# A change to a kernel

A Trainium2 kernel in Tile for eight cores. Each change is traced through the code before it is run; then its result is given, and at the end why.

## The inputs

From the reference program:

~~~python
kernel_name = 'mk_early_fusion_d1_tok_img2048_r4_0b6e7c'
~~~

The reference program's inputs, by name, type and shape, before any split over the cores:

~~~text
x: bfloat16 [8, 256, 64, 2]
txt: bfloat16 [8, 128, 512]
L0_tok_log_dt: bfloat16 [256]
L0_tok_B_ri: bfloat16 [256, 64, 2]
L0_tok_inv_A_real: bfloat16 [256, 64]
L0_tok_A_imag: bfloat16 [256, 64]
L0_attn_Wq: bfloat16 [512, 512]
L0_attn_Wk: bfloat16 [128, 512]
L0_attn_Wv: bfloat16 [128, 512]
L0_attn_Wo: bfloat16 [512, 512]
L0_ffn_gate_w: bfloat16 [64, 512]
L0_ffn_w_gate: bfloat16 [64, 512, 352]
L0_ffn_w_up: bfloat16 [64, 512, 352]
L0_ffn_w_down: bfloat16 [64, 352, 512]
L0_ffn_sw_gate: bfloat16 [512, 704]
L0_ffn_sw_up: bfloat16 [512, 704]
L0_ffn_sw_down: bfloat16 [704, 512]
~~~

## The kernel

This version passes the check below. Parts that the changes do not touch are left out, as marked.

~~~python
import numpy as np
import concourse.bass as bass
from concourse import mybir
F32 = mybir.dt.float32
F16 = mybir.dt.float16
BF = mybir.dt.bfloat16
ALU = mybir.AluOpType
ACT = mybir.ActivationFunctionType
AX = mybir.AxisListType
ET = mybir.EngineType
GROUPS = [list(range(8))]
ALL = ("core_a", "core_b", "hbm")
def input_shard_spec():
    return {
        "x": (None, ALL, None, None),
        "txt": (ALL, None, None),
        "L0_tok_log_dt": (ALL,),
        "L0_tok_B_ri": (ALL, None, None),
        "L0_tok_inv_A_real": (ALL, None),
        "L0_tok_A_imag": (ALL, None),
        "L0_ffn_w_gate": (ALL, None, None),
        "L0_ffn_w_up": (ALL, None, None),
        "L0_ffn_w_down": (ALL, None, None),
    }
def _bf16(a):
    import ml_dtypes
    return np.ascontiguousarray(a).astype(ml_dtypes.bfloat16)
def _consts():
    c = {}
    sx = np.zeros((128, 2, 4, 16), np.float32)
    for b in range(4):
        for h in range(32):
            sx[b * 32 + h, h // 16, b, h % 16] = 1
    c["cb"] = _bf16(np.concatenate([np.eye(128), sx.reshape(128, 128)], 1))
    inv = 1.0 / 10000.0 ** (np.arange(0, 32, 2, dtype=np.float32) / 32)
    fr = np.arange(384, dtype=np.float32)[:, None] * inv[None, :].astype(np.float32)
    emb = np.concatenate([fr, fr], -1)
    cos, sin = np.cos(emb).T, np.sin(emb).T.copy()
    sin[:16] *= -1
    c["rope"] = np.concatenate([np.tile(cos, (4, 1)), np.tile(sin, (4, 1))], 1).astype(np.float32)
    s1 = np.tile(np.arange(1, 65), 8)
    off = np.zeros((128, 64), np.float32)
    for r in range(8):
        for r2 in range(r + 1, 8):
            for e in range(8):
                off[r * 8 + e, r2 * 8 + e] = 1
    c["ch"] = np.concatenate([np.eye(128), np.tile(s1, (128, 1)), off], 1).astype(np.float16)
    c["ind"] = np.repeat(np.eye(8)[:, None, :], 128, 1).astype(np.float32)
    return c
def kernel(tc, ins, outs):
    nc = tc.nc
    out = outs[0]
    V, A, P, T, S = nc.vector, nc.scalar, nc.gpsimd, nc.tensor, nc.sync
    C = {k: nc.inline_tensor(v, name="c_" + k) for k, v in _consts().items()}
    base_d = nc.dram_tensor("base_d", [8, 128, 1536], BF)
    mo_d = [nc.dram_tensor("mo_d%d" % i, [16, 3072], BF) for i in range(4)]
    a2a_h = nc.dram_tensor("a2a_h", [8, 8, 2, 1024], F16)
    with tc.sbuf_pool(name="sb", bufs=1) as sb, tc.sbuf_pool(name="wk", bufs=2) as wk, \
            tc.manual_schedule(engines={ET.SP, ET.PE, ET.DVE, ET.Activation}):
        ps_cm = tc.psum_pool(name="ps", bufs=1)
        ps = ps_cm.__enter__()
        def mm_ps(dt=F32, shape=(128, 512)):
            return ps.tile(list(shape), dt, name="mm", tag="mm", bufs=2)
        def s_ps():
            return ps.tile([128, 512], F32, name="sp", tag="sp", bufs=2)
        def big_ps(dt=F32, shape=(128, 2, 512)):
            return ps.tile(list(shape), dt, name="big", tag="big", bufs=2)
        ew_cm = tc.sbuf_pool(name="ew", bufs=1)
        ew = ew_cm.__enter__()
        par = ew.tile([32, 257], BF, name="par")
        S.dma_start(out=par[:, 0:64], in_=ins["L0_tok_inv_A_real"][:, :])
        S.dma_start(out=par[:, 256:257], in_=ins["L0_tok_log_dt"][:].rearrange("(h o) -> h o", o=1))
        S.dma_start(out=par[:, 64:128], in_=ins["L0_tok_A_imag"][:, :])
        S.dma_start(out=par[:, 128:256], in_=ins["L0_tok_B_ri"][:, :, :].rearrange("h n r -> h (n r)"))
        cb = sb.tile([128, 256], BF, name="cb")
        A.dma_start(out=cb[:], in_=C["cb"][:, :])
        idb = cb[:, 0:128]
        sx = cb[:, 128:256].rearrange("p (t f) -> p t f", t=2)
        xin = ew.tile([128, 2, 128], BF, name="xin")
        A.dma_start(out=xin[:], in_=ins["x"][:, :, :, :].rearrange("(t b) h n r -> t (b h) (n r)", t=2).rearrange("t p f -> p t f"))
        txt = sb.tile([128, 512], BF, name="txt")
        S.dma_start(out=txt[:], in_=ins["txt"][:, :, :].rearrange("o p f -> (o p) f"))
        wq = ew.tile([128, 4, 512], BF, name="wq")
        S.dma_start(out=wq[:], in_=ins["L0_attn_Wq"][:, :].rearrange("(c p) h -> p c h", p=128))
        wk_ = ew.tile([128, 512], BF, name="wk_")
        S.dma_start(out=wk_[:], in_=ins["L0_attn_Wk"][:, :])
        ch = sb.tile([128, 704], F16, name="ch")
        S.dma_start(out=ch[:], in_=C["ch"][:, :])
        id16 = ch[:, 0:128]
        iota = ch[:, 128:640].rearrange("p (t f) -> p t f", t=8)
        offm = ch[0:64, 640:704]
        wv = ew.tile([128, 512], BF, name="wv")
        S.dma_start(out=wv[:], in_=ins["L0_attn_Wv"][:, :])
        gw = ew.tile([64, 512], BF, name="gw")
        S.dma_start(out=gw[:], in_=ins["L0_ffn_gate_w"][:, :])
        wo = ew.tile([128, 4, 512], BF, name="wo")
        S.dma_start(out=wo[:], in_=ins["L0_attn_Wo"][:, :].rearrange("(c p) h -> p c h", p=128))
        rope = ew.tile([128, 2, 384], F32, name="rope")
        S.dma_start(out=rope[:], in_=C["rope"][:, :].rearrange("p (t f) -> p t f", t=2))
        pid = S.partition_id()
        ind = sb.tile([128, 8], F32, name="ind")
        S.dma_start(out=ind[:], in_=C["ind"][bass.ds(pid, 1), :, :].rearrange("o p f -> (o p) f"))
        swg = sb.tile([128, 4, 704], BF, name="swg")
        swu = sb.tile([128, 4, 704], BF, name="swu")
        swd = sb.tile([128, 6, 512], BF, name="swd")
        wg = sb.tile([128, 8, 4, 352], BF, name="wg")
        wu = sb.tile([128, 8, 4, 352], BF, name="wu")
        wd = sb.tile([128, 8, 3, 512], BF, name="wd")
        x_all = sb.tile([128, 8, 3, 512], F16, name="x_all")
        mgE = sb.tile([64, 768], F16, name="mgE")
        ones16 = sb.tile([128, 128], F16, name="ones16")
        P.memset(ones16[:], 1.0)
        negh = sb.tile([128, 3], F32, name="negh")
        P.memset(negh[:], -0.5)
        sm_cm = tc.sbuf_pool(name="ssm", bufs=1)
        sm_ = sm_cm.__enter__()
        pp = mm_ps()
        for hp in range(2):
            o = slice(64 * hp, 64 * hp + 64)
# ... lines 120 to 126 left out
        for hp in range(2):
# ... lines 128 to 132 left out
        pr = sm_.tile([128, 80], F32, name="pr")
        V.tensor_copy(pr[:], pp[:, 0:80])
        cx = sm_.tile([128, 2, 8, 16], F32, name="cx")
        A.copy(cx[:], ct[:, 0:256].rearrange("p (r b j) -> p r b j", r=2, b=8))
        sm = sm_.tile([128, 16, 16], F32, name="sm")
# ... lines 138 to 140 left out
        wqT = ew.tile([128, 4, 512], BF, name="wqT")
        wqR = ew.tile([128, 4, 512], BF, name="wqR")
        wkT = ew.tile([128, 4, 128], BF, name="wkT")
        wkR = ew.tile([128, 4, 128], BF, name="wkR")
        wvT = ew.tile([128, 4, 128], BF, name="wvT")
        woT = ew.tile([128, 4, 512], BF, name="woT")
        gwT = sb.tile([128, 4, 64], BF, name="gwT")
        def wtrans(src, np_=128):
            p = mm_ps(BF, (128, 4, np_))
            for kc in range(4):
                T.transpose(p[:, kc, :], src[:, kc * 128:(kc + 1) * 128], idb[0:np_, 0:np_])
            return p
        wqv = wqT[:].rearrange("p k (j g d) -> p k j g d", j=4, g=4)
        wqr = wqR[:].rearrange("p k (j g s d) -> p k j g s d", j=4, g=4, s=2)
# ... lines 155 to 164 left out
        p = wtrans(wv[:])
        A.copy(wvT[:], p[:])
        p = wtrans(gw[:], 64)
        A.copy(gwT[:], p[:])
        wop = ew.tile([128, 4, 4, 4, 32], BF, name="wop")
        P.tensor_copy(wop[:], wo[:].rearrange("p c (g j d) -> p c j g d", g=4, j=4))
        for c in range(4):
            p = mm_ps(BF, (128, 4, 128))
            for j in range(4):
                T.transpose(p[:, j, :], wop[:, c, j].rearrange("p g d -> p (g d)"), idb)
            A.copy(woT[:, :, c * 128:(c + 1) * 128], p[:])
        def layernorm(tiles, name, pool, xn=None):
            n = len(tiles)
            st = wk.tile([128, n, 6], F32, name=name + "st")
            mv = wk.tile([128, n, 2], F32, name=name + "mv")
            rs = wk.tile([128, n], F32, name=name + "rs")
            if xn is None:
                xn = pool.tile([128, n, 512], F16, name=name + "xn")
            for i, h in enumerate(tiles):
                V.bn_stats(st[:, i, :], h)
                V.bn_aggr(mv[:, i, :], st[:, i, :])
            V.tensor_scalar(rs[:], mv[:, :, 1], 1e-5, None, ALU.add)
            P.tensor_tensor(rs[:], rs[:], negh[:, 0:n], ALU.pow)
            for i, h in enumerate(tiles):
                V.tensor_scalar(xn[:, i, :], h, mv[:, i, 0:1], rs[:, i:i + 1], ALU.subtract, ALU.mult)
            return xn
        def xtrans(xn, dst, i, ti):
            p = mm_ps(F16, (128, 4, 128))
            for kc in range(4):
                T.transpose(p[:, kc, :], xn[:, i, kc * 128:(kc + 1) * 128], id16)
            A.copy(dst[:, :, ti * 128:(ti + 1) * 128], p[:])
        V.scalar_tensor_tensor(zi, pr[:, 16:32], 0.5, dt_, ALU.mult, ALU.mult)
        V.scalar_tensor_tensor(zn, na, 0.5, dt_, ALU.mult, ALU.mult)
# ... lines 198 to 205 left out
        dd = sm_.tile([128, 9, 2, 16], F32, name="dd")
        V.tensor_tensor(dd[:, 0, 0], z2, inv, ALU.mult)
        V.scalar_tensor_tensor(dd[:, 0, 1], zi, 2.0, inv, ALU.mult, ALU.mult)
        sq = sm_.tile([128, 2, 16], F32, name="sq")
# ... lines 210 to 223 left out
        W = sm_.tile([128, 2, 16, 32], F32, name="W")
        Wh = sm_.tile([128, 2, 16, 64], F16, name="Wh")
        wt1 = sm_.tile([128, 2, 16, 32], F32, name="wt1")
        wt2 = sm_.tile([128, 2, 16, 32], F32, name="wt2")
        cxt = cx[:].rearrange("p r b j -> p r j b")
        def bc(ap, k, n=2):
            return ap.unsqueeze(1).unsqueeze(3).to_broadcast([128, n, 16, k])
        P.tensor_tensor(wt1[:, :, :, 0:8], cxt, bc(fr, 8), ALU.mult)
# ... lines 232 to 240 left out
        Q = sm_.tile([128, 2, 16, 32], F32, name="Q")
        Qh = sm_.tile([128, 2, 16, 64], F16, name="Qh")
        qt1 = sm_.tile([128, 2, 16, 32], F32, name="qt1")
        qt2 = sm_.tile([128, 2, 16, 32], F32, name="qt2")
# ... lines 245 to 254 left out
        A.copy(Qh[:, :, :, 0:32], Q[:])
        A.copy(Wh[:, 0, :, 0:32], W[:, 0])
        A.mul(Wh[:, 1, :, 0:32], W[:, 1], -1.0)
        P.tensor_tensor(wt1[:], W[:], bc(dd[:, 8, 0], 32), ALU.mult)
        V.tensor_tensor(wt2[:], W[:], bc(dd[:, 8, 1], 32), ALU.mult)
        V.tensor_tensor(Wh[:, 0, :, 32:64], wt1[:, 0], wt2[:, 1], ALU.subtract)
        V.scalar_tensor_tensor(Wh[:, 1, :, 32:64], wt1[:, 1], -1.0, wt2[:, 0], ALU.mult, ALU.subtract)
        Y = sm_.tile([128, 1024], F16, name="Y")
        for hp in range(2):
            o = slice(64 * hp, 64 * hp + 64)
            yp = big_ps()
            for jj in range(2):
                for j in range(8 * jj, 8 * jj + 8):
                    dst = yp[o, jj, (j % 8) * 64:(j % 8) * 64 + 64]
                    for r in range(2):
                        T.matmul(dst, Wh[o, r, j, :], Qh[o, r, j, :], start=(r == 0), stop=(r == 1))
                if jj:
                    V.tensor_copy(Y[o, 512:1024], yp[o, 1])
                else:
                    A.copy(Y[o, 0:512], yp[o, 0])
        with tc.collective(replica_groups=GROUPS, shared_outs=[a2a_h[:, :, :, :]], sems=1) as cc:
            inc = cc.remote_dma_broadcast_einops(a2a_h[:, :, :, :], Y[:], remote_sem=cc.sems[0],
                                                 rearrange="R (t a S) f -> S a R t f", sizes={"t": 2, "a": 8})
            cc.wait_inc(cc.sems[0], inc, acquire=[a2a_h[:, :, :, :]])
        sm_cm.__exit__(None, None, None)
        att_cm = tc.sbuf_pool(name="att", bufs=1, reuse_waits="tile")
        att = att_cm.__enter__()
        hs = [att.tile([128, 512], F16, name="hs%d" % i) for i in range(2)]
# ... lines 283 to 285 left out
        S.dma_start(out=swg[:], in_=ins["L0_ffn_sw_gate"][:, :].rearrange("(c p) i -> p c i", p=128))
        S.dma_start(out=swu[:], in_=ins["L0_ffn_sw_up"][:, :].rearrange("(c p) i -> p c i", p=128))
        S.dma_start(out=swd[:, 0:5, :], in_=ins["L0_ffn_sw_down"][0:640, :].rearrange("(c p) i -> p c i", p=128))
        S.dma_start(out=swd[0:64, 5, :], in_=ins["L0_ffn_sw_down"][640:704, :])
        for e in range(8):
# ... lines 291 to 293 left out
            S.dma_start(out=wd[0:96, e, 2], in_=ins["L0_ffn_w_down"][e, 256:352])
        hres = [hs[0][:], hs[1][:], txt[:]]
        xT = att.tile([128, 4, 384], F16, name="xT")
        xnt = layernorm([txt[:]], "lt", att)
        xtrans(xnt, xT, 0, 2)
        for i in range(2):
            xns = layernorm([hres[i]], "ls%d" % i, att)
            xtrans(xns, xT, 0, i)
        qT = att.tile([128, 4, 384], F16, name="qT")
        kT = att.tile([128, 384], F16, name="kT")
        vv = att.tile([128, 3, 4, 33], F16, name="vv")
        P.memset(vv[:], 1.0)
        nmx = att.tile([128, 4, 3, 4, 32], F16, name="nmx")
        P.memset(nmx[:], 0.0)
        negm = att.tile([128, 4, 384], F16, name="negm")
        oT = att.tile([128, 4, 384], F16, name="oT")
        scale = 32.0 ** -0.5
        def proj_rope(dst, w, wr, direct):
# ... lines 312 to 316 left out
            t = att.tile([128, 2, 384], F32, name="rt", bufs=2)
# ... lines 318 to 320 left out
            else:
                A.copy(t[:], a[:, :, 0:384])
                P.tensor_tensor(t[:], t[:], rope[:], ALU.mult)
                P.tensor_tensor(dst, t[:, 0], t[:, 1], ALU.add)
        def proj_q(j):
            proj_rope(qT[:, j, :], wqT[:, :, j * 128:(j + 1) * 128], wqR[:, :, j * 128:(j + 1) * 128], j == 0)
        def proj_v(t):
            p = mm_ps()
            for kc in range(4):
                T.matmul(p[:, 0:128], xT[:, kc, t * 128:(t + 1) * 128], wvT[:, kc, :], start=(kc == 0), stop=(kc == 3))
            A.copy(vv[:, t, :, 0:32], p[:, 0:128].rearrange("p (g d) -> p g d", g=4))
        def s_unit(j, u):
            qt, pr_ = u // 2, u % 2
            for g in (2 * pr_, 2 * pr_ + 1):
                a = s_ps()
                o = slice(32 * g, 32 * g + 32)
                T.matmul(a[:, 0:384], qT[o, j, qt * 128:(qt + 1) * 128], kT[o, :], start=True, stop=True)
                V.tensor_reduce(nmx[:, j, qt, g, 0:1], a[:, 0:384], op=ALU.max, axis=AX.X, negate=True)
        def neg_max(j):
            p = mm_ps(F16, (128, 3, 128))
            for qt in range(3):
                T.transpose(p[:, qt, :], nmx[:, j, qt].rearrange("p g d -> p (g d)"), id16)
            A.copy(negm[:, j, :], p[:].rearrange("p a b -> p (a b)"))
        def e_unit(j, u):
            kt, pr_ = u // 2, 1 - u % 2
            a = big_ps()
            for gg in range(2):
                o = slice(32 * (2 * pr_ + gg), 32 * (2 * pr_ + gg) + 32)
                T.matmul(a[:, gg, 0:384], kT[o, kt * 128:(kt + 1) * 128], qT[o, j, :], start=True, stop=False)
            for gg in range(2):
                o = slice(32 * (2 * pr_ + gg), 32 * (2 * pr_ + gg) + 32)
                T.matmul(a[:, gg, 0:384], ones16[o, :], negm[o, j, :], start=False, stop=True)
            pt = att.tile([128, 2, 384], F16, name="pt", bufs=12)
            A.activation(pt[:], a[:, :, 0:384], ACT.Exp, scale=scale)
            return (kt, pr_), pt
        def att_av(j, pts):
            acc = mm_ps(F32, (128, 3, 4, 33))
            for qt in range(3):
                for g in range(4):
                    for kt in range(3):
                        T.matmul(acc[:, qt, g, :], pts[kt, g // 2][:, g % 2, qt * 128:(qt + 1) * 128], vv[:, kt, g, :],
                                 start=(kt == 0), stop=(kt == 2))
            rc = att.tile([128, 3, 4, 1], F32, name="rc", bufs=2)
            V.reciprocal(rc[:], acc[:, :, :, 32:33])
            on = att.tile([128, 3, 4, 32], F16, name="on", bufs=2)
            V.tensor_tensor(on[:], acc[:, :, :, 0:32], rc[:].to_broadcast([128, 3, 4, 32]), ALU.mult)
            return on
        def att_o(j, on):
            p = mm_ps(F16, (128, 3, 128))
            for qt in range(3):
                T.transpose(p[:, qt, :], on[:, qt].rearrange("p g d -> p (g d)"), id16)
            A.copy(oT[:, j, :], p[:].rearrange("p a b -> p (a b)"))
        proj_rope(kT[:], wkT[:], wkR[:], True)
        proj_q(0)
        for u in range(6):
            s_unit(0, u)
            if u == 1:
                proj_q(1)
            if u >= 3:
                proj_v(u - 3)
        s_unit(1, 0)
        neg_max(0)
        pts, on = [{} for _ in range(4)], [None] * 4
        for j in range(4):
            for u in range(6):
# ... lines 386 to 391 left out
                if j and u == 1:
                    on[j - 1] = att_av(j - 1, pts[j - 1])
                if j and u == 3:
                    att_o(j - 1, on[j - 1])
                if j < 2 and u == 3:
                    proj_q(j + 2)
            if j < 3:
                neg_max(j + 1)
        h2 = sb.tile([128, 3, 512], F32, name="h2")
        ha = big_ps()
        hb = s_ps()
        hp_ = [ha[:, 0, :], ha[:, 1, :], hb[:]]
        for t in range(3):
            for j in range(3):
                T.matmul(hp_[t], oT[:, j, t * 128:(t + 1) * 128], woT[:, j, :], start=(j == 0), stop=False)
        on[3] = att_av(3, pts[3])
        att_o(3, on[3])
        for t in range(3):
            T.matmul(hp_[t], oT[:, 3, t * 128:(t + 1) * 128], woT[:, 3, :], start=False, stop=True)
            V.tensor_tensor(h2[:, t, :], hp_[t], hres[t], ALU.add)
        ps_cm.__exit__(None, None, None)
        att_cm.__exit__(None, None, None)
        ew_cm.__exit__(None, None, None)
        late_cm = tc.sbuf_pool(name="late", bufs=1, reuse_waits="tile")
        late = late_cm.__enter__()
        pl_cm = tc.psum_pool(name="pl", bufs=1, reuse_waits="tile")
        pl = pl_cm.__enter__()
        def mm_ps(dt=F32, shape=(128, 512)):
            return pl.tile(list(shape), dt, name="mml", tag="mml", bufs=4)
        xn2 = late.tile([128, 3, 512], F16, name="xn2")
        xT2 = late.tile([128, 4, 384], F16, name="xT2")
        lgp = mm_ps()
        for t in range(3):
            layernorm([h2[:, t, :]], "l2", late, xn2[:, t:t + 1, :])
            xtrans(xn2, xT2, t, t)
        with tc.collective(replica_groups=GROUPS, shared_outs=[x_all[:]], sems=1, stream="x") as cc:
            inc = cc.remote_dma_broadcast_einops(x_all[:], xn2[:], remote_sem=cc.sems[0], repeat="R p t f -> S p R t f")
            cc.wait_inc(cc.sems[0], inc, acquire=[x_all[:]])
        for t in range(3):
            for kc in range(4):
                T.matmul(lgp[:, t * 64:(t + 1) * 64], xT2[:, kc, t * 128:(t + 1) * 128], gwT[:, kc, :],
                         start=(kc == 0), stop=(kc == 3))
        lg = late.tile([128, 3, 64], F32, name="lg")
        V.tensor_copy(lg[:], lgp[:, 0:192].rearrange("p (t e) -> p t e", t=3))
        mx8 = late.tile([128, 3, 8], F32, name="mx8")
        nm0 = late.tile([128, 3], F32, name="nm0")
        ssum = late.tile([128, 3], F32, name="ssum")
        mg = late.tile([128, 3, 2, 64], F16, name="mg")
        ex = late.tile([128, 3, 64], F32, name="ex")
# ... lines 441 to 447 left out
        for t in range(3):
            V.scalar_tensor_tensor(mg[:, t, 1, :], ex[:, t, :], ssum[:, t:t + 1], mg[:, t, 0, :], ALU.mult, ALU.mult)
        def big_buf(name):
            return late.tile([128, 6, 512], BF, name=name, tag="pe", bufs=3)
        aS = late.tile([128, 6, 384], BF, name="aS")
        base = late.tile([128, 1536], BF, name="base")
        cA = late.tile([64, 8, 8], BF, name="cA")
        c1 = late.tile([64, 8], BF, name="c1")
        P.memset(c1[:], 0.0)
        zero16 = late.tile([128, 8], F16, name="zero16")
        P.memset(zero16[:], 0.0)
        onesf = late.tile([64, 384], F16, name="onesf")
        P.memset(onesf[:], 1.0)
        def shared_up(it):
            n = 128 if it < 5 else 64
            a2 = [mm_ps(), mm_ps()]
            for w, ww in enumerate((swg, swu)):
                for kc in range(4):
                    T.matmul(a2[w][0:n, 0:384], ww[:, kc, it * 128:it * 128 + n], xT2[:, kc, :],
                             start=(kc == 0), stop=(kc == 3))
            sg = late.tile([128, 384], F32, name="sg", bufs=2)
            A.activation(sg[0:n], a2[0][0:n, 0:384], ACT.Silu)
            V.tensor_tensor(aS[0:n, it, :], a2[1][0:n, 0:384], sg[0:n], ALU.mult)
        def shared_down(t):
            p = mm_ps()
            for it in range(6):
                n = 128 if it < 5 else 64
                T.matmul(p[:], aS[0:n, it, t * 128:(t + 1) * 128], swd[0:n, it, :], start=(it == 0), stop=(it == 5))
            V.tensor_tensor(base[:, t * 512:(t + 1) * 512], p[:], h2[:, t, :], ALU.add)
        shared_up(0)
        mgp = mm_ps(F16, (64, 2, 384))
        for w in range(2):
            for t in range(3):
                T.transpose(mgp[:, w, t * 128:(t + 1) * 128], mg[:, t, w, :], id16)
        mgT = late.tile([64, 768], F16, name="mgT")
        V.tensor_copy(mgT[:], mgp[:].rearrange("p a b -> p (a b)"))
        with tc.collective(replica_groups=GROUPS, shared_outs=[mgE[:]], sems=1, stream="m") as cc:
            inc = cc.remote_dma_broadcast_einops(mgE[:], mgT[:], remote_sem=cc.sems[0],
                                                 rearrange="R (S e) f -> S (R e) f", sizes={"e": 8})
            cc.wait_inc(cc.sems[0], inc, acquire=[mgE[:]])
        cnt = mm_ps()
        for t in range(3):
            T.matmul(cnt[0:64, 0:1], mg[:, t, 0, :], ones16[:, 0:1], start=(t == 0), stop=(t == 2))
        V.tensor_scalar(c1[:, 0:1], cnt[0:64, 0:1], 64.0, None, ALU.min)
        for it in range(1, 6):
            shared_up(it)
        inc_ = late.tile([64, 384], F32, name="inc_")
        tot = late.tile([64, 1], F16, name="tot")
        V.tensor_tensor_scan(inc_[:], onesf[:], mgE[:, 0:384], 0.0, ALU.mult, ALU.add)
        V.tensor_copy(tot[:], inc_[:, 383:384])
        shared_down(0)
        op = mm_ps()
        T.matmul(op[0:64, 0:1], offm, tot[:], start=True, stop=True)
        offs = late.tile([64, 1], F32, name="offs")
        V.tensor_copy(offs[:], op[0:64, 0:1])
        pv = late.tile([64, 384], F16, name="pv")
        V.scalar_tensor_tensor(pv[:], inc_[:], offs[:], mgE[:, 0:384], ALU.add, ALU.mult)
        shared_down(1)
        pvp = mm_ps(F16, (128, 2, 3, 64))
        for t in range(3):
            T.transpose(pvp[:, 0, t, :], pv[:, t * 128:(t + 1) * 128], id16[0:64, 0:64])
            T.transpose(pvp[:, 1, t, :], mgE[:, 384 + t * 128:384 + (t + 1) * 128], id16[0:64, 0:64])
        pvT = late.tile([128, 2, 3, 64], F16, name="pvT")
        V.tensor_copy(pvT[:], pvp[:])
        shared_down(2)
        with tc.collective(replica_groups=GROUPS, shared_outs=[base_d[:, :, :], cA[:]], sems=1, stream="b") as cc:
            inc = cc.remote_dma_broadcast_einops(base_d[:, :, :], base[:], remote_sem=cc.sems[0], repeat="R p f -> S R p f")
            inc += cc.remote_dma_broadcast_einops(cA[:], c1[:], remote_sem=cc.sems[0], repeat="R p f -> S p R f")
            cc.wait_inc(cc.sems[0], inc, acquire=[base_d[:, :, :], cA[:]])
        for b in range(4, 8):
            S.dma_start(out=out[b].rearrange("(t p) f -> p t f", p=128),
                        in_=base_d[b].rearrange("p (t f) -> p t f", t=3))
        def moe(hf):
            mb = late.tile([128, 4, 1536], BF, name="mb", tag="mb")
            for r in range(4):
                P.tensor_scalar(mb[:, r, :], base[:], ind[:, 4 * hf + r:4 * hf + r + 1], None, ALU.mult)
            selT = late.tile([128, 12, 4, 128], F16, name="selT", tag="selT")
            X = pl.tile([128, 4, 512], F32, name="X", tag="X", bufs=1)
            gp = mm_ps()
            T.matmul(gp[:, 0:8], id16, zero16[:], start=True, stop=False)
            for tt in range(12):
                r, t = 4 * hf + tt // 3, tt % 3
                sel = late.tile([128, 8, 64], F16, name="sel", tag="sel", bufs=4)
# ... lines 531 to 535 left out
                for q in range(4):
                    T.matmul(gp[:, 2 * q:2 * q + 2], sf[:, q * 128:(q + 1) * 128], pvT[:, 1, t, r * 8 + 2 * q:r * 8 + 2 * q + 2],
                             start=False, stop=(tt == 11 and q == 3))
                    T.transpose(p[:, q, :], sf[:, q * 128:(q + 1) * 128], id16)
                A.copy(selT[:, tt], p[:])
            XT = late.tile([128, 4, 512], F16, name="XT", tag="XT")
            A.copy(XT[:, 0:2, :], X[:, 0:2, :])
            V.tensor_copy(XT[:, 2:4, :], X[:, 2:4, :])
            gs = late.tile([128, 4], F32, name="gs", tag="gs")
            V.tensor_copy(gs[0:64], gp[0:64, 0:8:2])
            V.tensor_copy(gs[64:128], gp[64:128, 1:8:2])
            ysb = late.tile([128, 4, 512], F16, name="ysb", tag="ysb")
            for q in range(4):
# ... lines 549 to 558 left out
                sg = late.tile([128, 384], F32, name="sgm", tag="sgm", bufs=2)
                am = late.tile([128, 3, 2, 64], BF, name="am", tag="am", bufs=2)
# ... lines 561 to 565 left out
                for it in range(3):
                    n = 128 if it < 2 else 96
                    for ee in range(2):
                        T.matmul(yp[64 * ee:64 * ee + 64, :], am[0:n, it, ee, :], wd[0:n, 2 * q + ee, it, :],
                                 start=(it == 0), stop=(it == 2))
                A.activation(ysb[:, q, :], yp[:], ACT.Copy, scale=gs[:, q:q + 1])
            for h in range(2):
                part = big_buf("part")
                for tt in range(6):
                    p = mm_ps()
                    for q in range(4):
                        T.matmul(p[:], selT[:, 6 * h + tt, q, :], ysb[:, q, :], start=(q == 0), stop=(q == 3))
                    i = 6 * h + tt
                    V.tensor_tensor(part[:, tt, :], p[:], mb[:, i // 3, (i % 3) * 512:(i % 3 + 1) * 512], ALU.add)
                mo = mo_d[2 * hf + h]
                with tc.collective(replica_groups=GROUPS, shared_outs=[mo[:, :]], shared_ins=[part[:]], sems=1,
                                   stream="r%d" % h) as cc:
                    inc = cc.remote_dma_broadcast_einops(mo[:, :], part[:].rearrange("p t f -> p (t f)"), remote_sem=cc.sems[0],
                                                         reduce="R (S p) f -> S p f", op=ALU.add)
                    cc.wait_inc(cc.sems[0], inc, acquire=[mo[:, :]], acquire_for_writing=[part[:]])
            for h in range(2):
                mo = mo_d[2 * hf + h]
                every = big_buf("every")
                with tc.collective(replica_groups=GROUPS, shared_outs=[every[:]], sems=1, stream="g%d" % h) as cc:
                    inc = cc.remote_dma_broadcast_einops(every[:].rearrange("p t f -> p (t f)"), mo[:, :], remote_sem=cc.sems[0],
                                                         repeat="R p f -> S (R p) f")
                    cc.wait_inc(cc.sems[0], inc, acquire=[every[:]])
                b0 = 4 * hf + 2 * h
                S.dma_start(out=out[b0:b0 + 2].rearrange("b (t p) f -> p (b t) f", p=128), in_=every[:])
        moe(0)
        few = late.tile([64, 2], F32, name="few")
        fwh = late.tile([64, 1], F16, name="fwh")
# ... lines 598 to 601 left out
        flag = late.tile([1, 1], mybir.dt.int32, name="flag")
# ... lines 603 to 609 left out
~~~

## The check

Each version is built for the chip and then run in the instruction-level simulator with its race detector on. The run must end, and the outputs must be finite and agree with the reference within bounds. A version can fail by a data race, a semaphore race, a deadlock, NaN or inf, wrong values, a read of memory that it has not written, or a refusal by the build. The simulator fills memory that was never written with NaN and refuses most reads of bytes that still belong to an earlier tile. Tile gives a tile its slot at its first write; tiles of one tag take their slots in the order in which the code first writes them, while other ready work may be reordered; a deadlock over slots is found when the kernel is built.

## Change 1, to the kernel above

~~~diff
--- before.py
+++ after.py
@@ -8,6 +8,7 @@
 ACT = mybir.ActivationFunctionType
 AX = mybir.AxisListType
 ET = mybir.EngineType
+WARM = 256
 GROUPS = [list(range(8))]
 ALL = ("core_a", "core_b", "hbm")
 def input_shard_spec():
@@ -53,16 +54,17 @@
     V, A, P, T, S = nc.vector, nc.scalar, nc.gpsimd, nc.tensor, nc.sync
     C = {k: nc.inline_tensor(v, name="c_" + k) for k, v in _consts().items()}
     base_d = nc.dram_tensor("base_d", [8, 128, 1536], BF)
-    mo_d = [nc.dram_tensor("mo_d%d" % i, [16, 3072], BF) for i in range(4)]
+    mo_d = [nc.dram_tensor("mo_d%d" % i, [16, 2048], BF) for i in range(6)]
     a2a_h = nc.dram_tensor("a2a_h", [8, 8, 2, 1024], F16)
     with tc.sbuf_pool(name="sb", bufs=1) as sb, tc.sbuf_pool(name="wk", bufs=2) as wk, \
             tc.manual_schedule(engines={ET.SP, ET.PE, ET.DVE, ET.Activation}):
         ps_cm = tc.psum_pool(name="ps", bufs=1)
         ps = ps_cm.__enter__()
         def mm_ps(dt=F32, shape=(128, 512)):
-            return ps.tile(list(shape), dt, name="mm", tag="mm", bufs=2)
-        def s_ps():
-            return ps.tile([128, 512], F32, name="sp", tag="sp", bufs=2)
+            return ps.tile(list(shape), dt, name="mm", tag="mm", bufs=1)
+        def s_ps(dt=F32, shape=(128, 512)):
+            return ps.tile(list(shape), dt, name="sp", tag="sp", bufs=3)
+        tp_ps = s_ps
         def big_ps(dt=F32, shape=(128, 2, 512)):
             return ps.tile(list(shape), dt, name="big", tag="big", bufs=2)
         ew_cm = tc.sbuf_pool(name="ew", bufs=1)
@@ -107,11 +109,9 @@
         wu = sb.tile([128, 8, 4, 352], BF, name="wu")
         wd = sb.tile([128, 8, 3, 512], BF, name="wd")
         x_all = sb.tile([128, 8, 3, 512], F16, name="x_all")
-        mgE = sb.tile([64, 768], F16, name="mgE")
+        mgE = sb.tile([64, 776], F16, name="mgE")
         ones16 = sb.tile([128, 128], F16, name="ones16")
         P.memset(ones16[:], 1.0)
-        negh = sb.tile([128, 3], F32, name="negh")
-        P.memset(negh[:], -0.5)
         sm_cm = tc.sbuf_pool(name="ssm", bufs=1)
         sm_ = sm_cm.__enter__()
         pp = mm_ps()
@@ -146,7 +146,7 @@
         woT = ew.tile([128, 4, 512], BF, name="woT")
         gwT = sb.tile([128, 4, 64], BF, name="gwT")
         def wtrans(src, np_=128):
-            p = mm_ps(BF, (128, 4, np_))
+            p = s_ps(BF, (128, 4, np_))
             for kc in range(4):
                 T.transpose(p[:, kc, :], src[:, kc * 128:(kc + 1) * 128], idb[0:np_, 0:np_])
             return p
@@ -166,30 +166,18 @@
         A.copy(wvT[:], p[:])
         p = wtrans(gw[:], 64)
         A.copy(gwT[:], p[:])
-        wop = ew.tile([128, 4, 4, 4, 32], BF, name="wop")
-        P.tensor_copy(wop[:], wo[:].rearrange("p c (g j d) -> p c j g d", g=4, j=4))
-        for c in range(4):
-            p = mm_ps(BF, (128, 4, 128))
-            for j in range(4):
-                T.transpose(p[:, j, :], wop[:, c, j].rearrange("p g d -> p (g d)"), idb)
-            A.copy(woT[:, :, c * 128:(c + 1) * 128], p[:])
-        def layernorm(tiles, name, pool, xn=None):
-            n = len(tiles)
-            st = wk.tile([128, n, 6], F32, name=name + "st")
-            mv = wk.tile([128, n, 2], F32, name=name + "mv")
-            rs = wk.tile([128, n], F32, name=name + "rs")
-            if xn is None:
-                xn = pool.tile([128, n, 512], F16, name=name + "xn")
-            for i, h in enumerate(tiles):
-                V.bn_stats(st[:, i, :], h)
-                V.bn_aggr(mv[:, i, :], st[:, i, :])
-            V.tensor_scalar(rs[:], mv[:, :, 1], 1e-5, None, ALU.add)
-            P.tensor_tensor(rs[:], rs[:], negh[:, 0:n], ALU.pow)
-            for i, h in enumerate(tiles):
-                V.tensor_scalar(xn[:, i, :], h, mv[:, i, 0:1], rs[:, i:i + 1], ALU.subtract, ALU.mult)
-            return xn
+        def ln_stats(h):
+            st = wk.tile([128, 6], F32, name="lnst", bufs=3)
+            mv = wk.tile([128, 2], F32, name="lnmv", bufs=3)
+            rs = wk.tile([128, 1], F32, name="lnrs", bufs=3)
+            V.bn_stats(st[:], h)
+            V.bn_aggr(mv[:], st[:])
+            P.tensor_scalar(rs[:], mv[:, 1:2], 1e-5, -0.5, ALU.add, ALU.pow)
+            return mv, rs
+        def ln_apply(dst, h, mv, rs):
+            V.tensor_scalar(dst, h, mv[:, 0:1], rs[:], ALU.subtract, ALU.mult)
         def xtrans(xn, dst, i, ti):
-            p = mm_ps(F16, (128, 4, 128))
+            p = tp_ps(F16, (128, 4, 128))
             for kc in range(4):
                 T.transpose(p[:, kc, :], xn[:, i, kc * 128:(kc + 1) * 128], id16)
             A.copy(dst[:, :, ti * 128:(ti + 1) * 128], p[:])
@@ -256,22 +244,25 @@
         A.copy(Wh[:, 0, :, 0:32], W[:, 0])
         A.mul(Wh[:, 1, :, 0:32], W[:, 1], -1.0)
         P.tensor_tensor(wt1[:], W[:], bc(dd[:, 8, 0], 32), ALU.mult)
+        wop = ew.tile([128, 4, 4, 4, 32], BF, name="wop")
+        P.tensor_copy(wop[:], wo[:].rearrange("p c (g j d) -> p c j g d", g=4, j=4))
         V.tensor_tensor(wt2[:], W[:], bc(dd[:, 8, 1], 32), ALU.mult)
         V.tensor_tensor(Wh[:, 0, :, 32:64], wt1[:, 0], wt2[:, 1], ALU.subtract)
         V.scalar_tensor_tensor(Wh[:, 1, :, 32:64], wt1[:, 1], -1.0, wt2[:, 0], ALU.mult, ALU.subtract)
+        xnt = ew.tile([128, 1, 512], F16, name="xnt")
+        mvr = ln_stats(txt[:])
+        ln_apply(xnt[:, 0, :], txt[:], *mvr)
         Y = sm_.tile([128, 1024], F16, name="Y")
-        for hp in range(2):
-            o = slice(64 * hp, 64 * hp + 64)
-            yp = big_ps()
-            for jj in range(2):
-                for j in range(8 * jj, 8 * jj + 8):
-                    dst = yp[o, jj, (j % 8) * 64:(j % 8) * 64 + 64]
-                    for r in range(2):
+        yps = [[s_ps(), s_ps()], [s_ps(), mm_ps()]]
+        for jj in range(2):
+            for j in range(8 * jj, 8 * jj + 8):
+                for r in range(2):
+                    for hp in range(2):
+                        o = slice(64 * hp, 64 * hp + 64)
+                        dst = yps[jj][hp][o, (j % 8) * 64:(j % 8) * 64 + 64]
                         T.matmul(dst, Wh[o, r, j, :], Qh[o, r, j, :], start=(r == 0), stop=(r == 1))
-                if jj:
-                    V.tensor_copy(Y[o, 512:1024], yp[o, 1])
-                else:
-                    A.copy(Y[o, 0:512], yp[o, 0])
+            V.tensor_copy(Y[0:64, 512 * jj:512 * jj + 512], yps[jj][0][0:64])
+            A.copy(Y[64:128, 512 * jj:512 * jj + 512], yps[jj][1][64:128])
         with tc.collective(replica_groups=GROUPS, shared_outs=[a2a_h[:, :, :, :]], sems=1) as cc:
             inc = cc.remote_dma_broadcast_einops(a2a_h[:, :, :, :], Y[:], remote_sem=cc.sems[0],
                                                  rearrange="R (t a S) f -> S a R t f", sizes={"t": 2, "a": 8})
@@ -294,10 +285,16 @@
             S.dma_start(out=wd[0:96, e, 2], in_=ins["L0_ffn_w_down"][e, 256:352])
         hres = [hs[0][:], hs[1][:], txt[:]]
         xT = att.tile([128, 4, 384], F16, name="xT")
-        xnt = layernorm([txt[:]], "lt", att)
         xtrans(xnt, xT, 0, 2)
+        for c in range(4):
+            p = s_ps(BF, (128, 4, 128))
+            for j in range(4):
+                T.transpose(p[:, j, :], wop[:, c, j].rearrange("p g d -> p (g d)"), idb)
+            A.copy(woT[:, :, c * 128:(c + 1) * 128], p[:])
+        st2 = [ln_stats(hres[i]) for i in range(2)]
         for i in range(2):
-            xns = layernorm([hres[i]], "ls%d" % i, att)
+            xns = att.tile([128, 1, 512], F16, name="xns", bufs=2)
+            ln_apply(xns[:, 0, :], hres[i], *st2[i])
             xtrans(xns, xT, 0, i)
         qT = att.tile([128, 4, 384], F16, name="qT")
         kT = att.tile([128, 384], F16, name="kT")
@@ -344,6 +341,7 @@
         def e_unit(j, u):
             kt, pr_ = u // 2, 1 - u % 2
             a = big_ps()
+            T.matmul(a[:, 0, 0:WARM], id16, xT[:, 0, 0:WARM], start=True, stop=True)
             for gg in range(2):
                 o = slice(32 * (2 * pr_ + gg), 32 * (2 * pr_ + gg) + 32)
                 T.matmul(a[:, gg, 0:384], kT[o, kt * 128:(kt + 1) * 128], qT[o, j, :], start=True, stop=False)
@@ -374,13 +372,14 @@
         proj_q(0)
         for u in range(6):
             s_unit(0, u)
-            if u == 1:
-                proj_q(1)
-            if u >= 3:
-                proj_v(u - 3)
+            if u % 2 == 0:
+                proj_q(u // 2 + 1)
+            else:
+                proj_v(u // 2)
         s_unit(1, 0)
         neg_max(0)
         pts, on = [{} for _ in range(4)], [None] * 4
+        hp_ = []
         for j in range(4):
             for u in range(6):
                 key, pt = e_unit(j, u)
@@ -393,22 +392,30 @@
                     on[j - 1] = att_av(j - 1, pts[j - 1])
                 if j and u == 3:
                     att_o(j - 1, on[j - 1])
-                if j < 2 and u == 3:
-                    proj_q(j + 2)
+                if j == 3 and u == 2:
+                    for t in range(3):
+                        hp_.append(s_ps())
+                        T.matmul(hp_[t][:], id16 if t < 2 else idb, hres[t], start=True, stop=False)
+                        for jj in range(2):
+                            T.matmul(hp_[t][:], oT[:, jj, t * 128:(t + 1) * 128], woT[:, jj, :], start=False, stop=False)
+                if j == 3 and u == 5:
+                    for t in range(3):
+                        T.matmul(hp_[t][:], oT[:, 2, t * 128:(t + 1) * 128], woT[:, 2, :], start=False, stop=False)
             if j < 3:
                 neg_max(j + 1)
-        h2 = sb.tile([128, 3, 512], F32, name="h2")
-        ha = big_ps()
-        hb = s_ps()
-        hp_ = [ha[:, 0, :], ha[:, 1, :], hb[:]]
-        for t in range(3):
-            for j in range(3):
-                T.matmul(hp_[t], oT[:, j, t * 128:(t + 1) * 128], woT[:, j, :], start=(j == 0), stop=False)
         on[3] = att_av(3, pts[3])
         att_o(3, on[3])
         for t in range(3):
-            T.matmul(hp_[t], oT[:, 3, t * 128:(t + 1) * 128], woT[:, 3, :], start=False, stop=True)
-            V.tensor_tensor(h2[:, t, :], hp_[t], hres[t], ALU.add)
+            T.matmul(hp_[t][:], oT[:, 3, t * 128:(t + 1) * 128], woT[:, 3, :], start=False, stop=True)
+        xn2 = sb.tile([128, 3, 512], F16, name="xn2")
+        h2 = sb.tile([128, 3, 512], F32, name="h2")
+        for t in range(3):
+            mv, rs = ln_stats(hp_[t][:])
+            nb = wk.tile([128, 1], F32, name="lnnb", bufs=3)
+            V.scalar_tensor_tensor(nb[:], mv[:, 0:1], -1.0, rs[:], ALU.mult, ALU.mult)
+            A.activation(xn2[:, t, :], hp_[t][:], ACT.Identity, bias=nb[:], scale=rs[:])
+        for t in range(3):
+            A.copy(h2[:, t, :], hp_[t][:])
         ps_cm.__exit__(None, None, None)
         att_cm.__exit__(None, None, None)
         ew_cm.__exit__(None, None, None)
@@ -418,15 +425,19 @@
         pl = pl_cm.__enter__()
         def mm_ps(dt=F32, shape=(128, 512)):
             return pl.tile(list(shape), dt, name="mml", tag="mml", bufs=4)
-        xn2 = late.tile([128, 3, 512], F16, name="xn2")
+        tp_ps = mm_ps
         xT2 = late.tile([128, 4, 384], F16, name="xT2")
+        def x_send(o, i):
+            with tc.collective(replica_groups=GROUPS, shared_outs=[x_all[o]], sems=1, stream="x%d" % i) as cc:
+                inc = cc.remote_dma_broadcast_einops(x_all[o], xn2[o], remote_sem=cc.sems[0], repeat="R p t f -> S p R t f")
+                cc.wait_inc(cc.sems[0], inc, acquire=[x_all[o]])
+        for t in range(3):
+            p = tp_ps(F16, (128, 4, 128))
+            for kc in range(4):
+                T.transpose(p[:, kc, :], xn2[:, t, kc * 128:(kc + 1) * 128], id16)
+            V.tensor_copy(xT2[:, :, t * 128:(t + 1) * 128], p[:])
+        x_send(slice(0, 64), 0)
         lgp = mm_ps()
-        for t in range(3):
-            layernorm([h2[:, t, :]], "l2", late, xn2[:, t:t + 1, :])
-            xtrans(xn2, xT2, t, t)
-        with tc.collective(replica_groups=GROUPS, shared_outs=[x_all[:]], sems=1, stream="x") as cc:
-            inc = cc.remote_dma_broadcast_einops(x_all[:], xn2[:], remote_sem=cc.sems[0], repeat="R p t f -> S p R t f")
-            cc.wait_inc(cc.sems[0], inc, acquire=[x_all[:]])
         for t in range(3):
             for kc in range(4):
                 T.matmul(lgp[:, t * 64:(t + 1) * 64], xT2[:, kc, t * 128:(t + 1) * 128], gwT[:, kc, :],
@@ -447,8 +458,6 @@
         V.reciprocal(ssum[:], ssum[:])
         for t in range(3):
             V.scalar_tensor_tensor(mg[:, t, 1, :], ex[:, t, :], ssum[:, t:t + 1], mg[:, t, 0, :], ALU.mult, ALU.mult)
-        def big_buf(name):
-            return late.tile([128, 6, 512], BF, name=name, tag="pe", bufs=3)
         aS = late.tile([128, 6, 384], BF, name="aS")
         base = late.tile([128, 1536], BF, name="base")
         cA = late.tile([64, 8, 8], BF, name="cA")
@@ -458,7 +467,8 @@
         P.memset(zero16[:], 0.0)
         onesf = late.tile([64, 384], F16, name="onesf")
         P.memset(onesf[:], 1.0)
-        def shared_up(it):
+        silu = {}
+        def shared_up(it, mul=True):
             n = 128 if it < 5 else 64
             a2 = [mm_ps(), mm_ps()]
             for w, ww in enumerate((swg, swu)):
@@ -467,60 +477,69 @@
                              start=(kc == 0), stop=(kc == 3))
             sg = late.tile([128, 384], F32, name="sg", bufs=2)
             A.activation(sg[0:n], a2[0][0:n, 0:384], ACT.Silu)
-            V.tensor_tensor(aS[0:n, it, :], a2[1][0:n, 0:384], sg[0:n], ALU.mult)
+            silu[it] = n, a2[1], sg
+            if mul:
+                shared_mul(it)
+        def shared_mul(it):
+            n, a, sg = silu[it]
+            V.tensor_tensor(aS[0:n, it, :], a[0:n, 0:384], sg[0:n], ALU.mult)
         def shared_down(t):
             p = mm_ps()
             for it in range(6):
                 n = 128 if it < 5 else 64
                 T.matmul(p[:], aS[0:n, it, t * 128:(t + 1) * 128], swd[0:n, it, :], start=(it == 0), stop=(it == 5))
             V.tensor_tensor(base[:, t * 512:(t + 1) * 512], p[:], h2[:, t, :], ALU.add)
-        shared_up(0)
-        mgp = mm_ps(F16, (64, 2, 384))
-        for w in range(2):
-            for t in range(3):
-                T.transpose(mgp[:, w, t * 128:(t + 1) * 128], mg[:, t, w, :], id16)
-        mgT = late.tile([64, 768], F16, name="mgT")
-        V.tensor_copy(mgT[:], mgp[:].rearrange("p a b -> p (a b)"))
+        mgT = late.tile([64, 776], F16, name="mgT")
+        mT = late.tile([64, 384], F16, name="mT")
+        inc_ = late.tile([64, 384], F32, name="inc_")
+        mgp = mm_ps(F16, (64, 384))
+        for t in range(3):
+            T.transpose(mgp[:, t * 128:(t + 1) * 128], mg[:, t, 0, :], id16)
+        V.tensor_copy(mT[:], mgp[:])
+        shared_up(0, mul=False)
+        mgp = mm_ps(F16, (64, 384))
+        for t in range(3):
+            T.transpose(mgp[:, t * 128:(t + 1) * 128], mg[:, t, 1, :], id16)
+        V.tensor_tensor_scan(inc_[:], onesf[:], mT[:], 0.0, ALU.mult, ALU.add)
+        V.tensor_copy(mgT[:, 384:768], mgp[:])
+        V.tensor_tensor(mgT[:, 0:384], inc_[:], mT[:], ALU.mult)
+        V.tensor_copy(mgT[:, 768:776], inc_[:, 376:384])
         with tc.collective(replica_groups=GROUPS, shared_outs=[mgE[:]], sems=1, stream="m") as cc:
             inc = cc.remote_dma_broadcast_einops(mgE[:], mgT[:], remote_sem=cc.sems[0],
                                                  rearrange="R (S e) f -> S (R e) f", sizes={"e": 8})
             cc.wait_inc(cc.sems[0], inc, acquire=[mgE[:]])
-        cnt = mm_ps()
-        for t in range(3):
-            T.matmul(cnt[0:64, 0:1], mg[:, t, 0, :], ones16[:, 0:1], start=(t == 0), stop=(t == 2))
-        V.tensor_scalar(c1[:, 0:1], cnt[0:64, 0:1], 64.0, None, ALU.min)
-        for it in range(1, 6):
+        x_send(slice(64, 128), 1)
+        V.tensor_scalar(c1[:, 0:1], inc_[:, 383:384], 64.0, None, ALU.min)
+        shared_mul(0)
+        for it in range(1, 4):
             shared_up(it)
-        inc_ = late.tile([64, 384], F32, name="inc_")
-        tot = late.tile([64, 1], F16, name="tot")
-        V.tensor_tensor_scan(inc_[:], onesf[:], mgE[:, 0:384], 0.0, ALU.mult, ALU.add)
-        V.tensor_copy(tot[:], inc_[:, 383:384])
-        shared_down(0)
+        tot = mgE[:, 775:776]
         op = mm_ps()
-        T.matmul(op[0:64, 0:1], offm, tot[:], start=True, stop=True)
+        T.matmul(op[0:64, 0:1], offm, tot, start=True, stop=True)
         offs = late.tile([64, 1], F32, name="offs")
         V.tensor_copy(offs[:], op[0:64, 0:1])
         pv = late.tile([64, 384], F16, name="pv")
-        V.scalar_tensor_tensor(pv[:], inc_[:], offs[:], mgE[:, 0:384], ALU.add, ALU.mult)
-        shared_down(1)
+        V.tensor_scalar(pv[:], mgE[:, 0:384], 0.0, offs[:], ALU.is_gt, ALU.mult)
+        V.tensor_tensor(pv[:], pv[:], mgE[:, 0:384], ALU.add)
+        shared_up(4)
         pvp = mm_ps(F16, (128, 2, 3, 64))
         for t in range(3):
             T.transpose(pvp[:, 0, t, :], pv[:, t * 128:(t + 1) * 128], id16[0:64, 0:64])
             T.transpose(pvp[:, 1, t, :], mgE[:, 384 + t * 128:384 + (t + 1) * 128], id16[0:64, 0:64])
         pvT = late.tile([128, 2, 3, 64], F16, name="pvT")
         V.tensor_copy(pvT[:], pvp[:])
-        shared_down(2)
-        with tc.collective(replica_groups=GROUPS, shared_outs=[base_d[:, :, :], cA[:]], sems=1, stream="b") as cc:
-            inc = cc.remote_dma_broadcast_einops(base_d[:, :, :], base[:], remote_sem=cc.sems[0], repeat="R p f -> S R p f")
-            inc += cc.remote_dma_broadcast_einops(cA[:], c1[:], remote_sem=cc.sems[0], repeat="R p f -> S p R f")
-            cc.wait_inc(cc.sems[0], inc, acquire=[base_d[:, :, :], cA[:]])
-        for b in range(4, 8):
-            S.dma_start(out=out[b].rearrange("(t p) f -> p t f", p=128),
-                        in_=base_d[b].rearrange("p (t f) -> p t f", t=3))
+        shared_up(5)
+        def finish_base():
+            for t in range(3):
+                shared_down(t)
+            with tc.collective(replica_groups=GROUPS, shared_outs=[base_d[:, :, :], cA[:]], sems=1, stream="b") as cc:
+                inc = cc.remote_dma_broadcast_einops(base_d[:, :, :], base[:], remote_sem=cc.sems[0], repeat="R p f -> S R p f")
+                inc += cc.remote_dma_broadcast_einops(cA[:], c1[:], remote_sem=cc.sems[0], repeat="R p f -> S p R f")
+                cc.wait_inc(cc.sems[0], inc, acquire=[base_d[:, :, :], cA[:]])
+            for b in range(4, 8):
+                S.dma_start(out=out[b].rearrange("(t p) f -> p t f", p=128),
+                            in_=base_d[b].rearrange("p (t f) -> p t f", t=3))
         def moe(hf):
-            mb = late.tile([128, 4, 1536], BF, name="mb", tag="mb")
-            for r in range(4):
-                P.tensor_scalar(mb[:, r, :], base[:], ind[:, 4 * hf + r:4 * hf + r + 1], None, ALU.mult)
             selT = late.tile([128, 12, 4, 128], F16, name="selT", tag="selT")
             X = pl.tile([128, 4, 512], F32, name="X", tag="X", bufs=1)
             gp = mm_ps()
@@ -538,6 +557,8 @@
                              start=False, stop=(tt == 11 and q == 3))
                     T.transpose(p[:, q, :], sf[:, q * 128:(q + 1) * 128], id16)
                 A.copy(selT[:, tt], p[:])
+            if hf == 0:
+                finish_base()
             XT = late.tile([128, 4, 512], F16, name="XT", tag="XT")
             A.copy(XT[:, 0:2, :], X[:, 0:2, :])
             V.tensor_copy(XT[:, 2:4, :], X[:, 2:4, :])
@@ -569,29 +590,36 @@
                         T.matmul(yp[64 * ee:64 * ee + 64, :], am[0:n, it, ee, :], wd[0:n, 2 * q + ee, it, :],
                                  start=(it == 0), stop=(it == 2))
                 A.activation(ysb[:, q, :], yp[:], ACT.Copy, scale=gs[:, q:q + 1])
-            for h in range(2):
-                part = big_buf("part")
-                for tt in range(6):
+            def combine(h):
+                part = late.tile([128, 4, 512], BF, name="part", tag="pe", bufs=5)
+                for tt in range(4):
                     p = mm_ps()
+                    i = 4 * h + tt
                     for q in range(4):
-                        T.matmul(p[:], selT[:, 6 * h + tt, q, :], ysb[:, q, :], start=(q == 0), stop=(q == 3))
-                    i = 6 * h + tt
-                    V.tensor_tensor(part[:, tt, :], p[:], mb[:, i // 3, (i % 3) * 512:(i % 3 + 1) * 512], ALU.add)
-                mo = mo_d[2 * hf + h]
+                        T.matmul(p[:], selT[:, i, q, :], ysb[:, q, :], start=(q == 0), stop=(q == 3))
+                    V.scalar_tensor_tensor(part[:, tt, :], base[:, (i % 3) * 512:(i % 3 + 1) * 512],
+                                           ind[:, 4 * hf + i // 3:4 * hf + i // 3 + 1], p[:], ALU.mult, ALU.add)
+                mo = mo_d[3 * hf + h]
                 with tc.collective(replica_groups=GROUPS, shared_outs=[mo[:, :]], shared_ins=[part[:]], sems=1,
                                    stream="r%d" % h) as cc:
                     inc = cc.remote_dma_broadcast_einops(mo[:, :], part[:].rearrange("p t f -> p (t f)"), remote_sem=cc.sems[0],
                                                          reduce="R (S p) f -> S p f", op=ALU.add)
                     cc.wait_inc(cc.sems[0], inc, acquire=[mo[:, :]], acquire_for_writing=[part[:]])
-            for h in range(2):
-                mo = mo_d[2 * hf + h]
-                every = big_buf("every")
+            def gather(h):
+                mo = mo_d[3 * hf + h]
+                every = late.tile([128, 4, 512], BF, name="every", tag="pe", bufs=5)
                 with tc.collective(replica_groups=GROUPS, shared_outs=[every[:]], sems=1, stream="g%d" % h) as cc:
                     inc = cc.remote_dma_broadcast_einops(every[:].rearrange("p t f -> p (t f)"), mo[:, :], remote_sem=cc.sems[0],
                                                          repeat="R p f -> S (R p) f")
                     cc.wait_inc(cc.sems[0], inc, acquire=[every[:]])
-                b0 = 4 * hf + 2 * h
-                S.dma_start(out=out[b0:b0 + 2].rearrange("b (t p) f -> p (b t) f", p=128), in_=every[:])
+                rows = out[:, :, :].rearrange("b s f -> (b s) f")[(12 * hf + 4 * h) * 128:(12 * hf + 4 * h + 4) * 128]
+                S.dma_start(out=rows.rearrange("(t p) f -> p t f", p=128), in_=every[:])
+            combine(0)
+            combine(1)
+            gather(0)
+            combine(2)
+            gather(1)
+            gather(2)
         moe(0)
         few = late.tile([64, 2], F32, name="few")
         fwh = late.tile([64, 1], F16, name="fwh")
~~~

### Trace

1. Hunks in order.
- `mo_d`: six [16, 2048] tensors.
- PSUM tags of `ps`: `mm` 2→1, `sp` 2→3; `tp_ps` names the transpose allocator.
- `mgE` [64, 776]; `negh` removed; `wtrans` on `sp`.
- `layernorm` split into `ln_stats`/`ln_apply`; `xnt` moved earlier; `wop` copy and `woT` transposes moved later.
- `Y` goes through four single-bank tiles.
- `e_unit` gains a 256-column matmul; `proj_q`/`proj_v` are reordered.
- `hp_` moves to three `sp` tiles, with the residual added on PE; `xn2` moves to `sb`.
- `x_all` is sent in two partition halves.
- The scan now precedes the `m` collective; `finish_base` is deferred into `moe(0)`.
- `combine`/`gather` run in three parts on tag `pe`, bufs 5.

2. PSUM total. `ps`: `mm` 1 + `sp` 3 + `big` 2×2 = 8 banks. `pl`: `mml` 4 + `X` 4 = 8. The Trainium skill's PSUM page gives eight, so both fit. The new BF and F16 uses of `sp` take 128×4×2 = 1024 bytes, within one bank.

3. SBUF in the attention phase, where `sb` gains `xn2`. In `sb`: cb 512, txt 1024, ch 1408, ind 32, swg and swu 11264, swd 6144, wg and wu 45056, wd 24576, x_all 24576, mgE 1552, ones16 256, gwT 512, h2 6144, xn2 3072; sum 126128. `ew`: par 544 padded, xin 512, wq 4096, wk_/wv/gw 3072, wo 4096, rope 3072, wqT/wqR 8192, wkT/wkR/wvT 3072, woT 4096, wop 4096, xnt 1024; sum 35872. `att`: hs 2048, xT 3072, xns 2048, qT 3072, kT 768, vv 800, nmx/negm/oT 9216, rt 6144, pt 18432, rc 192 at most, on 1536; 47328. `wk`: four tags × 3 × 32 = 384. Total 209712 bytes against about 208 KiB. About 3.2 KiB remain on the printed tiles; some left-out lines could hold another tile, so this closes with a thin margin. In `late`, `mb` (12288) goes away and `pe` goes from 18432 to 20480, a net loss.

4. `Y`. For jj=0, j=0 the PE issues r=0 for hp 0 and hp 1, then r=1. Does one `start=True` clear another open group's bits? `yps[0][0]` and `yps[0][1]` are different tiles, hence different banks. Inside one bank, group j ends at r=1 before j+1 starts. At jj=1 the tiles are the third `sp` and the one `mm`. Copies read only `[0:64]` and `[64:128]`, exactly the rows written. All 1024 columns of both halves are covered before the send. Closed.

5. Slots with `mm` at one buffer. `neg_max`, `proj_v`, `att_av` and `att_o` each write one tile and queue its evacuation directly. At j=1,u=1 `acc` is freed by the DVE multiply, and at u=3 `att_o` takes it. `on` does not depend on a later PE tile. `pp` is read by `V.tensor_copy(pr[:], ...)`, which needs only its own matmuls. `ct`'s allocation and the s_unit calls of the loop are left out.

6. `hp_`. At j=3,u=2 three `sp` tiles open and stay open. Does anything later need `sp`? The printed calls after that are `e_unit` (big) and `att_av`/`att_o` (mm). The loop lines that call `s_unit` are partly left out; the scores of j=3 must already be done for `neg_max(3)` at the end of j=2. Data: `oT` 0 and 1 are written by j=2,u=3; `oT` 2 at j=3,u=3, before its use at u=5; `oT` 3 after the loop. Each bank has one `start=True` (the identity matmul) and one `stop=True`. `id16` pairs with F16 `hs`, `idb` with BF `txt`. The sum equals the old residual.

7. The warm matmul. `a[:, 0, 0:WARM]` writes 256 columns of bank 0, then `kT/qT` with `start=True` writes 384 columns on all 128 partitions. The skill's PSUM page says `first_mm` clears the bits of the bank and overwrites, and that matmuls complete in program order. It also warns of different row tiles of one tiling mode in one bank; here a full-array matmul precedes a 32-row one, a different mode, and that page does not state such a pair as a collision. The product is overwritten, so no value survives. `xT` was filled by three `xtrans` calls earlier.

8. Layer norm. `P.tensor_scalar(rs, mv[:,1:2], 1e-5, -0.5, add, pow)` reads SBUF only, legal for GpSimd. `bn_stats` reads PSUM on DVE, legal. `nb = -mean*rs`, then Identity with `scale=rs` and `bias=nb` gives (x-mean)·rs. With `bufs=3` all three t keep their tiles. `h2` is copied before `ps_cm.__exit__`. No printed line still names `negh`.

9. Projections: u=0,2,4 give `proj_q` 1,2,3; u=1,3,5 give `proj_v` 0,1,2. All of them precede the main loop.

10. Routing. `mT` is the mask, and `inc_` its scan before the send. `mgT` columns 0:384, 384:768 and 768:776 are all written before the send. Column 775 is `inc_[:,383]`, the local total, at most 384, exact in F16. The rearrangement puts source R, expert e on row R·8+e, as `offm` expects. `pv = (v>0)*offs + v` equals (inc+offs)*mask; rounding above 2048 cannot hit slots 1..64. `c1` is the same count as the removed `cnt` matmul.

11. `mml` with `mul=False`: `mgp`, a2[0], a2[1], second `mgp` make four. a2[1] waits for `shared_mul(0)`, which follows DVE work on tiles already produced. No later `mml` write precedes that release in a cycle.

12. `x_send`: halves 0:64 and 64:128 cover all of `x_all`, on streams x0 and x1 with one semaphore each. `xn2` is complete and never rewritten. The readers in `moe` are left out in part; each half's `acquire` names the bytes.

13. `finish_base` runs after the selection loop with `gp` holding one `mml` slot; three remain. `aS` 0..5 are written by `shared_up(5)`. `base` is filled there, before `combine(0)` reads it; `cA` before `few`.

14. `combine`: i = 0..3, 4..7, 8..11 take `base` column block i%3 and `ind` column 4hf+i//3, replacing `mb`. One PSUM operand, `p`. `part` flattens to 2048, and (S p) = 8×16 = 128 matches `mo_d[3*hf+h]`, indices 0..5. Output rows (12hf+4h)·128 step by 512 up to 3072.

15. `pe` order: part0, part1, every0, part2, every1, every2. The sixth needs one of five slots back; `acquire_for_writing=[part[:]]` of r0 frees part0, and r0 does not wait on g2. No cycle; the collective sequence is identical on every core.

16. Weighing: no certain fault. The riskiest new access is `every2` over part0's bytes, written by remote cores, closed by r0's `acquire_for_writing`. Remaining doubt is the SBUF margin of about 3.2 KiB, the extra collective streams, and the left-out lines. A pass is forecast.

Verdict before the run: it passes the check (chance of passing: 77 in 100).

### Result

The version was refused by the build.

~~~text
AssertionError: tensor_scalar on nc.gpsimd: op0=add and op1=pow must each be one of bypass, add, subtract, mult, max, min, is_equal, is_gt, is_ge, is_le, is_lt, the Pool engine's TENSOR_SCALAR op set (neuron-cc: NCC_IXCG966 "Instruction engine check failed (Pool)"; a bit-vector op pair is a Vector-engine-only form there, NCC_IBIR766). not_equal and the bit-vector ops run on nc.vector.tensor_scalar; divide, pow, mod and abs_max on neither engine's tensor_scalar
~~~

## Trying a fix

The build refuses a `tensor_scalar` on `nc.gpsimd` with op0=add and op1=pow, because pow is absent from the Pool engine's printed TENSOR_SCALAR op set. The line is `P.tensor_scalar(rs[:], mv[:, 1:2], 1e-5, -0.5, ALU.add, ALU.pow)` in the new `ln_stats`, which fused the old DVE add and Pool `tensor_tensor` pow. The same hunk set removed `negh`, the exponent operand of that pow. Reading SBUF only, as step 8 argued, does not make the op pair legal. The message also denies pow to `nc.vector.tensor_scalar`, so moving the fused line to DVE cannot help. A repair has to supply the add as one instruction and the power as the two-tensor form that the passing kernel built, with one column of -0.5. All calls share `ln_stats`, and no other printed Pool `tensor_scalar` remains.

~~~diff
--- before.py
+++ after.py
@@ -113,4 +113,6 @@
         ones16 = sb.tile([128, 128], F16, name="ones16")
         P.memset(ones16[:], 1.0)
+        negh = sb.tile([128, 1], F32, name="negh")
+        P.memset(negh[:], -0.5)
         sm_cm = tc.sbuf_pool(name="ssm", bufs=1)
         sm_ = sm_cm.__enter__()
@@ -173,5 +175,6 @@
             V.bn_stats(st[:], h)
             V.bn_aggr(mv[:], st[:])
-            P.tensor_scalar(rs[:], mv[:, 1:2], 1e-5, -0.5, ALU.add, ALU.pow)
+            V.tensor_scalar(rs[:], mv[:, 1:2], 1e-5, None, ALU.add)
+            P.tensor_tensor(rs[:], rs[:], negh[:], ALU.pow)
             return mv, rs
         def ln_apply(dst, h, mv, rs):
~~~

Both instruction forms stood in the passing `layernorm`, and `rs` keeps its [128, 1] shape, so the refusal should go. `negh` adds one padded 32-byte slot to `sb`, small beside the roughly 3.2 KiB margin of step 3. The DVE-to-Pool-to-DVE chain has no cycle. The refusal came early in the build, so the slot order with one `mm` buffer, the split sends and the warm matmul remain untested and could hide a second fault. A pass is somewhat likelier than not. Chance of passing: 66 in 100.

The patched version passed the check.

The run confirms that the refusal is gone and the rest of the change holds in the simulator; the patched version was not run on a chip. The patch cures the fault for the check by issuing the power in another instruction. It gives up only the fusion and the removal of `negh`; no printed line needs the same mending. The try's "has to" is too strong: a square root on ScalarE together with a reciprocal on VectorE is another form of this power, which no run here tested. The slot order, split sends and warm matmul passed together, and no run tested any of them alone.

## Why change 1 failed

The deciding rule is that an op is legal for an instruction form on an engine, not for an engine as a whole. The message gives the op set of Pool's `tensor_scalar`, without `pow`; the passing kernel shows `pow` accepted in Pool's `tensor_tensor`. Before the change the epsilon was added by a `tensor_scalar` on VectorE, and the power ran on GpSimd as a `tensor_tensor`, with its exponent in a tile. The patched version restores that split and computes the same (var + 1e-5)^-0.5.

On a chip. The build refuses this version, so no program exists and nothing reaches a chip.

The trace in hindsight. Step 8 went wrong. It closed the call with "reads SBUF only, legal for GpSimd". That tests the memory of the operands, which the Trainium skill's PSUM page does settle, and assumes that the op pair is legal for the instruction. The diff gave a reason to ask: it removed a separate add, a `tensor_tensor` with `ALU.pow` and the constant tile `negh`. No printed line of the passing kernel uses `pow` in a `tensor_scalar`; that showed the form was unproven, though the list itself comes from the message. Step 8 also noted that no line still names `negh`, but took it only as a dangling-name check.

Step 11 counts four `mml` tiles from `mgp` on; `lgp`, of the same tag, comes earlier and its copy to `lg` frees it, so the conclusion stands. Step 15's "No cycle" agrees with the patched version, which built and ran to its end. Step 16's "no certain fault" is false for the same reason as step 8, and its list of remaining doubts does not name this call.

To carry over. When a change moves an op into another instruction form or onto another engine, check each op, op0 and op1 alike, against the op set of that form on that engine; per the message, `pow` is in neither Pool's nor the Vector engine's `tensor_scalar`.
